# A change to a kernel

A Trainium2 kernel in raw Bass. Each change is traced through the code before it is run; then its result is given, and at the end why.

## The inputs

The reference program's inputs, by name, type and shape:

~~~text
x: float32 [8, 64, 256]
ctx_1024: float32 [8, 1024, 256]
mask_BxSxS2_ik1: int32 [8, 64, 1024]
L0_xattn_w_q: float32 [256, 256]
L0_xattn_w_k: float32 [256, 256]
L0_xattn_w_v: float32 [256, 256]
L0_xattn_w_o: float32 [256, 256]
L0_xattn_b_q: float32 [256]
L0_xattn_b_k: float32 [256]
L0_xattn_b_v: float32 [256]
L0_xattn_b_o: float32 [256]
L0_attn_log_dt: float32 [256, 1]
L0_attn_inv_w_real: float32 [256, 16]
L0_attn_w_imaginary: float32 [256, 16]
L0_attn_B: float32 [256, 16, 2]
L0_attn_P: float32 [1, 256, 16, 2]
L0_attn_C: float32 [256, 16, 2]
L0_attn_D: float32 [256]
L0_ffn_keys: float32 [16, 256]
L0_ffn_w1: float32 [16, 1024, 256]
L0_ffn_b1: float32 [16, 1024]
L0_ffn_w2: float32 [16, 256, 1024]
L0_ffn_b2: float32 [16, 256]
L0_ffn_rw: float32 [16, 256]
L0_ffn_rb: float32 [16]
L1_xattn_gamma: float32 [256]
L1_xattn_beta: float32 [256]
L1_attn_W_in: float32 [1024, 256]
L1_attn_W_out: float32 [256, 512]
L1_attn_W_sB: float32 [16, 512]
L1_attn_W_sC: float32 [16, 512]
L1_attn_W_sD1: float32 [128, 512]
L1_attn_W_sD2: float32 [512, 128]
L1_attn_conv_w: float32 [512, 1, 4]
L1_attn_conv_b: float32 [512]
L1_attn_A_param: float32 [512, 16]
L1_attn_D_param: float32 [512]
L1_ffn_gate_w: float32 [8, 256]
L1_ffn_wg: float32 [8, 128, 256]
L1_ffn_wu: float32 [8, 128, 256]
L1_ffn_wd: float32 [8, 256, 128]
L1_ffn_sg: float32 [128, 256]
L1_ffn_su: float32 [128, 256]
L1_ffn_sd: float32 [256, 128]
~~~

## The kernel

This version passes the check below. Parts that the changes do not touch are left out, as marked.

~~~python
from contextlib import ExitStack
import concourse.bass as bass
import numpy as np
from concourse import mybir
F32 = mybir.dt.float32
F32R = mybir.dt.float32r
I32 = mybir.dt.int32
ACT = mybir.ActivationFunctionType
ALU = mybir.AluOpType
AX = mybir.AxisListType
P = 128
B, S, D = 8, 64, 256
KEYS = 1024
TOK = B * S
TC = TOK // P
DC = D // P
KC = KEYS // P
HEADS, DH = 16, 16
HPC = HEADS // DC
PAIRS, PAIR_W = HPC // 2, 2 * DH
EPS = 1e-5
NSTATE, MODES = 16, 5
E0, TOP0, F0 = 16, 4, 1024
# ... lines 24 to 44 left out
FW = 3 * D
EARLY_F, EARLY_HI = 7, 6
SPLIT1_AT = {GROUPS * m + g: 3 * (m - 1) + (g - 1) // 2 for m in (1, 2) for g in (1, 3, 5)}
LAYERS = 6
# ... lines 49 to 55 stand in the diff
HALF_B = B // 2
SPLIT_ROWS = 2
A_BANKS, LOW_BANK, BC_BANK = ((2, 2, 3, 3), (4, 5, 6, 7)), 0, 1
A_FIRST = (3, 0, 1, 2)
A_SECOND = (0, 1, 3, 2)
X1_BANKS = (4, 5)
UP_BANKS, LAST_UP_BANKS, DOWN_BANKS, TURN_BANK = (0, 1, 7, 3), (0, 1, 7), (4, 5), 6
EARLY_BANKS, ROUTE_BANKS = (7, 6, 7, 7), (7, 6, 7, 6)
LOGIT_BANKS, SQUARE_BANK = (2, 4, 5, 0), 1
# ... lines 65 to 71 stand in the diff
    for name, width in widths:
# ... lines 73 to 81 stand in the diff
    ("wo", DC * D), ("log_dt", DC), ("inv_w", DC * NSTATE), ("w_im", DC * NSTATE), ("B", DC * NSTATE * 2),
    ("P", DC * NSTATE * 2), ("C", DC * NSTATE * 2), ("D", DC), ("keys", DC * E0), ("rw", DC * E0),
    ("b1", E0 * FC), ("w_in", DC * 2 * DI), ("w_sbc", CC * 2 * NSTATE), ("w_sd1", CC * DISCR), ("w_sd2", DI),
    ("conv_w", CC * KER), ("conv_b", CC), ("a_param", CC * NSTATE), ("d_param", CC), ("w_out", CC * D),
    ("gate_w", DC * ROUTED1)])
ROWS, ROWS_W = columns([("bv", D), ("bo", D), ("gamma", D), ("beta", D), ("rb", E0)])
def part(tile, layout, name):
    a, b = layout[name]
    return tile[:, a:b]
class Order:
    def __init__(self, eng, sem):
        self.eng, self.sem, self.count = eng, sem, 0
    def mark(self, ins):
        self.count += 1
        ins.then_inc(self.sem, 1)
    def settle(self):
        self.eng.wait_ge(self.sem, self.count)
    def step(self, ins):
        self.mark(ins)
        self.settle()
def over(ap, n, axis):
    ap = ap.unsqueeze(axis)
    shape = list(ap.shape)
    shape[axis] = n
    return ap.broadcast_to(shape)
def build(nc, d, out):
    ctx = ExitStack()
    with ctx:
        names = set()
        def sem(name):
            assert name not in names
            names.add(name)
            return ctx.enter_context(nc.semaphore(name))
        base = -(-nc.sbuf_base // 64) * 64
        place = {"common": base, "stage": base + STAGE_AT, "phase": base + PHASE_AT}
        ends = {"common": place["stage"], "stage": place["phase"], "phase": base + PLAN_END}
        def sb(region, name, shape, dt=F32):
            width = int(np.prod(shape[1:])) * 4
            at = place[region]
            place[region] = at + -(-width // 64) * 64
# ... lines 122 to 128 stand in the diff
        b2 = sb("common", "b2", [E0, D])
        X = sb("common", "X", [P, TC, D])
        xn = sb("common", "xn", [P, TC, D])
        xnT = sb("common", "xnT", [P, DC, TOK])
        stats = sb("common", "stats", [P, TC, 6])
        moments = sb("common", "moments", [P, TC, 2])
        vareps = sb("common", "vareps", [P, TC])
        rstd = sb("common", "rstd", [P, TC])
        taps = sb("common", "taps", [P, B, DC])
        key_sum = sb("common", "key_sum", [P, DC, E0])
        key_sq = sb("common", "key_sq", [P, DC, E0])
        stat2 = sb("common", "stat2", [P, TC, 4])
        exp_a = sb("common", "exp_a", [P, CC * NSTATE])
        ident_r = sb("common", "ident_r", [P, P], F32R)
        ident = part(table, TABLE, "ident")
        ones = part(table, TABLE, "ones")
        raw_at = [place["stage"], place["stage"] + EW * 4]
        staged = [sb("stage", f"raw{k + 1}", [P, EW]) for k in range(2)]
        place["stage"] = base + STAGE_AT
        ctx_hi, ctx_lo, ctx_raw = [], [], []
        for k in range(2):
            ctx_hi.append(sb("stage", f"ctx_hi{k}", [P, DC, KEYS], F32R))
            ctx_raw.append(nc.alloc_sbuf_tensor_at(f"ctx_raw{k}", [P, DC, KEYS], F32, offset=place["stage"]))
            ctx_lo.append(sb("stage", f"ctx_lo{k}", [P, DC, KEYS], F32R))
        top = place["phase"]
        s4g = [sb("phase", f"s4_g{k}", [P, MODES, DC * NSTATE]) for k in range(6)]
        s4p = sb("phase", "s4_p", [P, 8, MODES * DC, NSTATE])
        s4 = {n: sb("phase", "s4_" + n, [P, DC * NSTATE]) for n in ("wr", "wi", "ew")}
        s4v = sb("phase", "s4_v", [P, 7, DC * NSTATE])
        s4t = sb("phase", "s4_t", [P, DC * NSTATE])
        s4s = sb("phase", "s4_s", [P, 14, MODES, DC])
        s4dt = sb("phase", "s4_dt", [P, DC])
        s4l = [sb("phase", f"s4_l{k}", [P, B, DC, MODES]) for k in range(2)]
        w_kv = [[sb("phase", f"w_{n}_{part_of}", [P, DC, D], F32R) for part_of in ("hi", "lo")] for n in "kv"]
        k_split = [sb("phase", f"k_split{k}", [P, 2, KEYS // 2], F32R) for k in range(2)]
        k_rows = [sb("phase", f"k_rows{k}", [P, KEYS]) for k in range(KEY_SLOTS)]
        k_pair = [sb("phase", f"k_pair{k}", [P, KEYS], F32R) for k in range(KEY_SLOTS)]
        V = sb("phase", "V", [P, KC, D])
# ... lines 167 to 172 stand in the diff
        negmax = [sb("phase", f"negmax{k}", [P, 1]) for k in range(2)]
        sums = [sb("phase", f"sums{k}", [P, PAIRS]) for k in range(DC)]
        inv_sums = [sb("phase", f"inv_sums{k}", [P, PAIRS]) for k in range(DC)]
        inv_diag = sb("phase", "inv_diag", [P, PAIRS, P])
        own = sb("phase", "own", [P, 2, S])
        attn = sb("phase", "attn", [P, DC, P])
        place["phase"] = top
        tap_diag = sb("phase", "tap_diag", [P, DC, B, P])
        raw_at += [place["phase"] + EW * 4 * k for k in range(3)]
        raw_at = raw_at[-1:] + raw_at[:-1]
        raw = staged + [sb("phase", f"raw{k % WB}", [P, EW]) for k in range(3, WB + 1)]
        raw = raw[-1:] + raw[:-1]
        mid_at = place["phase"]
        mid_hi = [sb("phase", f"mid_hi{k}", [P, P], F32R) for k in range(HB)]
        mid_lo = [sb("phase", f"mid_lo{k}", [P, P], F32R) for k in range(HB)]
        mid = [nc.alloc_sbuf_tensor_at(f"mid{k}", [P, P], F32, offset=mid_at + k * P * 4) for k in range(HB)]
        xT = [sb("phase", f"xT{k}", [P, DC, P]) for k in range(2)]
        y_tile = [sb("phase", f"y_tile{k}", [P, D]) for k in range(YB)]
        logits = sb("phase", "logits", [P, TC, E0])
        sumsq = sb("phase", "sumsq", [P, TC])
        largest = sb("phase", "largest", [P, TC, 8])
        above = sb("phase", "above", [P, TC, E0])
        tied = sb("phase", "tied", [P, TC, E0])
        more = sb("phase", "more", [P, TC])
        rb = sb("phase", "rb", [P, E0])
        best = sb("phase", "best", [P, TC])
        gate = sb("phase", "gate", [P, TC, E0])
        gateT = sb("phase", "gateT", [E0, TC, P])
        nth = sb("phase", "nth", [P, TC, E0])
        past = sb("phase", "past", [P, E0, TOP0 - 1])
        extra = sb("phase", "extra", [P, E0])
        extra_sum = sb("phase", "extra_sum", [P, E0])
        shift = sb("phase", "shift", [P, E0])
        shifted = sb("phase", "shifted", [P, TC, E0])
        slot = sb("phase", "slot", [P, TC, E0])
        slot_f = sb("phase", "slot_f", [P, TC, TOP0])
        ended = sb("phase", "ended", [1, OVER, E0])
        owner_f = sb("phase", "owner_f", [1, OVER])
        assert place["phase"] <= top + 72 * 1024, place["phase"] - top
        place["phase"] = top + 72 * 1024
        aliased = place["phase"]
        x_rows = sb("phase", "x_rows", [P, TILES - HOT, D])
        w2_hi = [sb("phase", f"w2_hi{k}", [P, EW // 2], F32R) for k in range(2)]
        hot = [nc.alloc_sbuf_tensor_at(f"hot{i}", [P, TC, P], F32, offset=place["phase"] - (i + 1) * TC * P * 4) for i in range(HOT)]
        chosen = sb("phase", "chosen", [P, TC, TOP0, E0])
        gate_of = sb("phase", "gate_of", [P, TC, TOP0, E0])
        w2_lo = [nc.alloc_sbuf_tensor_at(f"w2_lo{k}", [P, EW // 2], F32R, offset=at + EW * 2) for k, at in enumerate(raw_at)]
        rel = sb("phase", "rel", [P, LAST, TC, TOP0])
        inside = sb("phase", "inside", [P, LAST, TC, TOP0])
        row_of = sb("phase", "row_of", [P, LAST, TC])
        share = sb("phase", "share", [P, LAST, TC])
        spreadT = [sb("phase", f"spreadT{k}", [P, TC, P]) for k in range(LAST)]
        place["phase"] = aliased + (X_PIECES[2] - HOT) * D * 4
        spread = [sb("phase", f"spread{k}", [P, TC, P]) for k in range(LAST)]
        place["phase"] = aliased
        y_rows = sb("phase", "y_rows", [P, TC * TOP0, D])
        place["phase"] = aliased
        squares = sb("phase", "squares", [P, TC, D])
        place["phase"] = aliased + 8 * 1024
        conv_act = sb("phase", "conv_act", [P, DC, TOK])
        place["common"], common_end = base, place["common"]
        zero = sb("common", "zero", [P, TILES * D // 8])
        inc = sb("common", "inc", [P, P])
        picked = sb("common", "picked", [P, E0, TC + 2])
        afresh = sb("common", "afresh", [P, E0, TC + 2])
        sel = sb("common", "sel", [P, TC, E0])
        passed = sb("common", "passed", [P, E0, TC + 2])
        pos = sb("common", "pos", [P, TC, E0])
        by_tile = sb("common", "by_tile", [P, E0])
        first_row = sb("common", "first_row", [P, E0])
        over_row = sb("common", "over_row", [P, E0])
        restart = sb("common", "restart", [P, TC, E0])
        earlier = sb("common", "earlier", [P, P + 1])
# ... lines 246 to 252 stand in the diff
        bc_rows = nc.dram_tensor("bc_rows", (2, NSTATE, TOK), F32, kind="Internal").ap()
        x_slots = nc.dram_tensor("x_slots", (TILES * P, D), F32, kind="Internal").ap()
        y_slots = nc.dram_tensor("y_slots", (TILES * P, D), F32, kind="Internal").ap()
        place["phase"] = top
        place["stage"] = base + STAGE_AT
        mask = [sb("phase", f"mask{k}", [P, KEYS], I32) for k in range(2)]
        ctxT2, ctxN2 = [], []
        for p in range(TC):
            ctxT2.append(sb("phase" if p else "stage", f"ctxT2{p}", [P, 2, DC, KEYS]))
            if p == TC - 1:
                mask_at = place["phase"]
                mask += [sb("phase", f"mask{q}", [P, KEYS], I32) for q in range(2, TC)]
                assert mask_at >= aliased + (X_PIECES[2] - HOT) * D * 4 and place["phase"] <= aliased + (TILES - WB + 2 - HOT) * D * 4
            ctxN2.append(sb("phase" if p else "stage", f"ctxN2{p}", [P, 2, KC, D]))
        probs2 = [sb("phase", f"probs2{k}", [P, KEYS]) for k in range(2)]
        probsT2 = [sb("phase", "probsT20", [P, KC, P])]
        mask_add = [nc.alloc_sbuf_tensor_at(f"mask_add{p}", [P, KEYS], F32R, offset=(mask_at + (p - 2) * KEYS * 4 if p >= 2 else top + p * KEYS * 4))
                    for p in range(TC)]
        place["phase"] = top
        probsT2.append(sb("phase", "probsT21", [P, KC, P]))
        place["phase"] = top
        place["stage"] = base + STAGE_AT
        BCbc = sb("phase", "BCbc", [P, 2, NSTATE, TOK])
        Bbc, Cbc = BCbc[:, 0], BCbc[:, 1]
        aT = sb("phase", "aT", [P, CC, TOK])
        gT = sb("phase", "gT", [P, CC, TOK])
        delta = sb("phase", "delta", [P, CC, TOK])
        drive = sb("phase", "drive", [P, CC, TOK])
        gated_sum = sb("phase", "gated_sum", [P, TOK])
        units = {"conv": place["phase"]}
        a_pad = sb("phase", "a_pad", [P, CC, B, S + KER - 1])
        a_last = [a_pad[:].rearrange("p c b s -> p (c b s)")[:, k * TOK:(k + 1) * TOK] for k in range(KER - 1)]
        conv_acc = sb("phase", "conv_acc", [P, CC, TOK])
        units["end"] = place["phase"]
        bc = sb("stage", "bc", [2 * NSTATE, TOK])
        lowT = sb("stage", "lowT", [P, TOK])
        acc = lowT
        inject = [sb("stage", f"inject{k}", [P, GS, TOK]) for k in range(2)]
# ... lines 291 to 297 stand in the diff
        raw_at1 += [unit("late", k) for k in range(2)]
        hi_at1 = [unit("conv", k) for k in range(5)] + [unit("first", 1)] + [unit("late", k) for k in (2, 3, 4)]
        wf = [nc.alloc_sbuf_tensor_at(f"wf{n}", [P, FW], F32, offset=raw_at1[n]) for n in range(E1)]
        f_lo = [nc.alloc_sbuf_tensor_at(f"f_lo{n}", [P, FW], F32R, offset=raw_at1[n]) for n in range(E1)]
        f_hi = [nc.alloc_sbuf_tensor_at(f"f_hi{n}", [P, FW], F32R, offset=hi_at1[n]) for n in range(E1)]
        place["phase"] = top + NSTATE * TOK * 4
        x1_hi = sb("phase", "x1_hi", [P, DC, TOK], F32R)
        x1_lo = sb("phase", "x1_lo", [P, DC, TOK], F32R)
        act_f = [sb("phase", f"act_f{k}", [P, TOK]) for k in range(FB)]
        hid_f = [sb("phase", f"hid_f{k}", [P, TOK]) for k in range(FB)]
        hid_hi = [sb("phase", f"hid_hi{k}", [P, TOK], F32R) for k in range(FB)]
        hid_lo = [sb("phase", f"hid_lo{k}", [P, TOK], F32R) for k in range(FB)]
        assert place["phase"] <= top + 2 * NSTATE * TOK * 4
        place["phase"] = unit("late", 5)
        logits1 = sb("phase", "logits1", [P, TC, ROUTED1])
        above1 = sb("phase", "above1", [P, TC, ROUTED1, ROUTED1])
        tied1 = sb("phase", "tied1", [P, TC, ROUTED1, ROUTED1])
        rank1 = sb("phase", "rank1", [P, TC, ROUTED1])
        best1 = sb("phase", "best1", [P, TC])
        gate1 = sb("phase", "gate1", [P, TC, E1])
        banks = ctx.enter_context(nc.psum_tensor("banks", [P, 8, 512], F32))
        def pb(i):
            return banks[:, i, :] if isinstance(i, int) else banks[:, bass.ds(i, 1), :].rearrange("p a n -> p (a n)")
        def two(i):
            return banks[:, 2 * i:2 * i + 2, :].rearrange("p a n -> p (a n)")
        loaded = {n: sem("loaded_" + n) for n in ("x", "first", "table", "later", "rows", "b2")}
# ... lines 324 to 326 left out
        dve_step, pool_step = sem("dve_step"), sem("pool_step")
# ... lines 328 to 331 left out
        q_done, q_hi_ready, q_lo_ready, heads_ready = sem("q_done"), sem("q_hi_ready"), sem("q_lo_ready"), sem("heads_ready")
# ... lines 333 to 343 left out
        front_turned, front_before = heads_ready, STACKS * B
# ... lines 345 to 414 left out
        def piece_at(b, step, last=False):
# ... lines 416 to 422 left out
        def _(sp):
            sp.dma_start(X[:], d["x"].rearrange("(c p) n -> p c n", p=P)).then_inc(loaded["x"], 16)
            sp.dma_start(table[:], d["table"]).then_inc(loaded["table"], 16)
            sp.dma_start(first[:], d["first"]).then_inc(loaded["first"], 16)
            sp.dma_start(ctx_raw[0][:], d["ctxT"][0]).then_inc(ctx_loaded, 16)
            sp.dma_start(rows[:], d["rows"]).then_inc(loaded["rows"], 16)
            sp.dma_start(later[:], d["later"]).then_inc(loaded["later"], 16)
            sp.dma_start(b2[:], d["b2"]).then_inc(loaded["b2"], 16)
            def load_queries(b):
                for z in range(4):
                    sp.dma_start(q_rows[PAIR_W * z:PAIR_W * (z + 1)],
                                 q_parts[z // 2, :, b * S:(b + 1) * S].rearrange("(r q) s -> q r s", q=PAIR_W)).then_inc(q_landed, 16)
# ... lines 435 to 439 left out
            def load_keys(b, c):
                for r in range(PAIRS):
# ... lines 442 to 444 left out
                    for z in range(2):
                        sp.dma_start(k_rows[i % KEY_SLOTS][64 * z:64 * (z + 1)], k_parts[c][:, PAIR_W * r:PAIR_W * (r + 1), :])\
                            .then_inc(k_landed[i % KEY_SLOTS], 16)
            for c in range(DC):
                sp.wait_ge(q_lo_ready, c + 1)
                sp.dma_start(q_parts[:, c * P:(c + 1) * P, :].rearrange("h p n -> p h n"), q_split[:, :, c, :].bitcast(F32)).then_inc(q_stored, 16)
# ... lines 451 to 458 left out
            def batch(b):
                store_keys(piece_at(b, KEYS_AT), 4 * b + 4, 1, 1)
                load_keys(b, 1)
                sp.wait_ge(heads_ready, STACKS * b + STACKS)
# ... lines 463 to 496 left out
            sp.dma_start(x_slots.rearrange("(p a) n -> p (a n)", p=P).rearrange("p (k n) -> p k n", k=8), over(zero[:], 8, 1))\
# ... lines 498 to 542 left out
            for k, landed in enumerate((rows_landed, c_landed)):
                for g in range(SPLIT_ROWS):
                    sp.dma_start(BCbc[:, k, GS * g:GS * (g + 1), :], over(bc_rows[k, GS * g:GS * (g + 1), :], P, 0)).then_inc(landed[g], 16)
            for g in range(SPLIT_ROWS, GROUPS):
                sp.dma_start(BCbc[:, :, GS * g:GS * (g + 1), :], over(bc_rows[:, GS * g:GS * (g + 1), :], P, 0)).then_inc(rows_landed[g], 16)
# ... lines 548 to 555 left out
        def _(pool):
            order = Order(pool, pool_step)
            def rstd_of(k, t):
                pool.wait_ge(var_ready, norm_of(k, t))
                nc.gpsimd.tensor_tensor(rstd[:, t:t + 1], vareps[:, t:t + 1], part(table, TABLE, "minus_half")[:, 0:1], ALU.pow)\
                    .then_inc(rstd_ready, 1)
            def split_heads(b):
                pool.wait_ge(q_landed, 64 * b + 64)
                for g in range(STACKS):
                    if not (isinstance(b, int) and b == 0):
# ... lines 566 to 572 stand in the diff
                    pool.wait_ge(scores_done, 8 * b + (i - 3))
                nc.gpsimd.tensor_copy(k_pair[i % KEY_SLOTS][:], k_rows[i % KEY_SLOTS][:]).then_inc(odd_ready, 1)
            def diagonals(b, c):
                pool.wait_ge(inverted, DC * b + (c + 1))
                if not (isinstance(b, int) and b == 0 and c == 0):
                    pool.wait_ge(quarter_done, 8 * b + (PAIRS * c - 3))
                nc.gpsimd.tensor_tensor(inv_diag[:], over(ident, PAIRS, 1), over(inv_sums[c][:], P, 2), ALU.mult)\
# ... lines 580 to 585 left out
            def filter_taps():
# ... lines 587 to 590 left out
                def modes(name):
                    return over(part(table, TABLE, name), N, 2)
                def poles(ap):
                    return over(ap, MODES, 1)
                def by_state(ap):
                    return over(ap, NSTATE, 2)
                pool.wait_ge(s4_exp, 2)
                pool.wait_ge(loaded["later"], 16)
                w3 = {n: s4[n][:].rearrange("p (c n) -> p c n", c=DC) for n in s4}
                im3 = part(later, LATER, "w_im").rearrange("p (c n) -> p c n", c=DC)
# ... lines 601 to 622 left out
                pair = {n: part(later, LATER, n).rearrange("p (n two) -> p n two", two=2) for n in ("B", "C", "P")}
# ... lines 624 to 658 left out
                for k in range(8):
                    tt(Z[k], s4p[:, k, :, 0].rearrange("p (m c) -> p m c", m=MODES), over(s4dt[:], MODES, 1), mul)
                yield
                cr, ci = (over(part(table, TABLE, n), DC, 2) for n in ("cr", "ci"))
# ... lines 663 to 686 left out
                one = part(table, TABLE, "minus_one").rearrange("p (m c) -> p m c", m=MODES)
# ... lines 688 to 699 left out
                for name, k in (("alpha", 0), ("beta", 1)):
                    for c in range(DC):
                        tt(s4l[k][:, :, c, :], over(Z[k][:, :, c], B, 1),
                           part(table, TABLE, name).rearrange("p (l m) -> p l m", l=B), mul)
# ... lines 704 to 707 left out
                nc.gpsimd.tensor_tensor(taps[:, 0, :], taps[:, 0, :], part(later, LATER, "D"), add).then_inc(taps_ready, 1)
                pool.wait_ge(taps_ready, 1)
                for c in range(DC):
                    nc.gpsimd.tensor_tensor(tap_diag[:, c], over(ident, B, 1), over(taps[:, :, c], P, 2), mul).then_inc(diag_made, 1)
# ... lines 712 to 717 stand in the diff
                                        w_kv[j][0][:].bitcast(F32), ALU.subtract).then_inc(w_lo_ready, 1)
            context_low(0, 0, range(1))
            split_heads(0)
# ... lines 721 to 752 left out
            order.step(nc.gpsimd.tensor_copy(ident_r[:], ident))
            pool.wait_ge(x_updated, 1)
            nc.gpsimd.memset(zero[:], 0.0).then_inc(pads_ready, 1)
            keys3 = part(later, LATER, "keys").rearrange("p (c e) -> p c e", c=DC)
            rw3 = part(later, LATER, "rw").rearrange("p (c e) -> p c e", c=DC)
# ... lines 758 to 780 left out
            def rstd_of_pair(p):
                pool.wait_ge(pair_var_ready, p + 1)
                nc.gpsimd.tensor_tensor(stat2[:, p, 3:4], stat2[:, p, 2:3], part(table, TABLE, "minus_half")[:, 0:1], ALU.pow)\
# ... lines 784 to 813 left out
            for h, cols in enumerate(HALVES):
                pool.wait_ge(first_tap, CC * (h + 1))
                pool.wait_ge(a_ready, h + 1)
                for k in range(KER - 1):
                    y, weighted = lagged(conv_acc[:, CC - 1, cols], a_last[k][:, cols], k)
                    ins = nc.gpsimd.tensor_tensor(y, y, weighted, ALU.add)
# ... lines 820 to 823 left out
            def injected(m):
                for g in range(GROUPS):
# ... lines 826 to 832 left out
                    nc.gpsimd.tensor_tensor(inject[g % 2][:], Bbc[:, GS * g:GS * (g + 1), :],
                                            over(drive[:, m, :], GS, 1), ALU.mult).then_inc(inject_ready, 1)
# ... lines 835 to 857 left out
        def _(act):
            def transposed(k):
                act.wait_ge(xt_done, 2 * k - 1)
                nc.scalar.activation(xnT[:, 0, :], pb(0), ACT.Copy).then_inc(xt0_ready, 1)
            def token_high(k, in_banks, to, ready, low_ready):
# ... lines 863 to 866 left out
                nc.scalar.activation(xnT[:, 0, :], pb(in_banks[0]), ACT.Copy).then_inc(xt0_ready, 1)
# ... lines 868 to 871 left out
            def key_rows(b, i):
                act.wait_ge(k_landed[i % KEY_SLOTS], 64 * b + (64 if i >= KEY_SLOTS else 32))
                if i >= KEY_SLOTS or not (isinstance(b, int) and b == 0):
                    act.wait_ge(scores_done, 8 * b + (i - 3))
                nc.scalar.activation(k_pair[i % KEY_SLOTS][:], k_rows[i % KEY_SLOTS][:], ACT.Copy).then_inc(even_ready, 1)
            def key_piece(piece, n, c, half, bank=4):
# ... lines 878 to 880 left out
                nc.scalar.activation(k_split[(2 * c + half) % 2][:, 0, :], pb(bank), ACT.Identity,
                                     bias=part(first, FIRST, "bk")[:, c:c + 1]).then_inc(k_hi_ready, 1)
            def batch(b, par, last):
                for i in range(8):
# ... lines 885 to 893 left out
                    nc.scalar.activation(probs[i % 2][:], two(i % 2), ACT.Exp, bias=negmax[i % 2][:], scale=0.25,
# ... lines 895 to 905 left out
                                     ACT.Copy).then_inc(pt1_ready, 1)
            act.wait_ge(loaded["first"], 16)
            for j, n in enumerate(("wk", "wv")):
                nc.scalar.activation(w_kv[j][0][:], part(first, FIRST, n).rearrange("p (c n) -> p c n", c=DC), ACT.Copy)\
# ... lines 910 to 918 stand in the diff
            act.wait_ge(loaded["later"], 16)
            nc.scalar.activation(s4dt[:], part(later, LATER, "log_dt"), ACT.Exp).then_inc(s4_exp, 1)
            nc.scalar.activation(s4["ew"][:], part(later, LATER, "inv_w"), ACT.Exp).then_inc(s4_exp, 1)
            key_rows(0, 0)
# ... lines 923 to 929 left out
            for c in range(DC):
                nc.scalar.activation(xnT[:, c, 0:FRONT], pb(c)[:, 0:FRONT], ACT.Copy).then_inc(front_ready, 1)
# ... lines 932 to 935 left out
            nc.scalar.activation(xnT[:, 0, FRONT:], pb(0)[:, FRONT:], ACT.Copy).then_inc(xt0_ready, 1)
# ... lines 937 to 939 left out
            def take_tokens(p, first, banks):
                act.wait_ge(early_turned, first + p + 1)
                nc.scalar.activation(xnT[:, :, p * P:(p + 1) * P], pb(banks[p])[:, 0:DC * P].rearrange("p (c n) -> p c n", c=DC),
# ... lines 943 to 949 left out
            b1 = part(later, LATER, "b1")
# ... lines 951 to 967 left out
            for i in range(TILES):
# ... lines 969 to 974 left out
                for u in range(UNITS):
# ... lines 976 to 983 left out
                    nc.scalar.activation(to, held, ACT.Gelu, bias=b1[:, bass.ds(at + u, 1)]).then_inc(gelu_done, 1)
# ... lines 985 to 993 left out
            def weights2(p):
# ... lines 995 to 998 left out
                nc.scalar.activation(probs2[k][:], two(k), ACT.Exp, bias=stat2[:, p, 0:1], scale=1.0 / 16,
# ... lines 1000 to 1014 left out
            def take_turned(cols, k):
                act.wait_ge(early_turned, 2 * TC + k + 1)
                for c in range(DC):
                    nc.scalar.activation(xnT[:, c, cols], pb(c)[:, cols], ACT.Copy).then_inc(early_ready, 1)
            def tap_first(h, m):
                act.wait_ge(ag_done, CC + m + 1 if h else (m | 1) + 1)
                nc.scalar.activation(conv_acc[:, m, HALVES[h]], a_held(h, m), ACT.Identity, scale=conv_w[:, m, KER - 1:KER],
                                     bias=part(later, LATER, "conv_b")[:, m:m + 1]).then_inc(first_tap, 1)
# ... lines 1023 to 1040 left out
            nc.scalar.activation(xnT[:, 0, TOK - P:TOK], pb(0)[:, TOK - P:TOK], ACT.Copy).then_inc(xt0_ready, 1)
# ... lines 1042 to 1050 left out
            nc.scalar.activation(exp_a[:], part(later, LATER, "a_param"), ACT.Exp, scale=-1.0).then_inc(expa_ready, 1)
# ... lines 1052 to 1062 left out
            def log_of_step(m):
                act.wait_ge(exp_soft, m + 1)
                nc.scalar.activation(drive[:, m, :], drive[:, m, :], ACT.Ln, bias=ones[:, 0:1]).then_inc(soft_ready, 1)
# ... lines 1066 to 1125 left out
        def _(dve):
            order = Order(dve, dve_step)
# ... lines 1128 to 1148 left out
            def transposed(k):
                dve.wait_ge(xt_done, 2 * k)
                nc.vector.tensor_copy(xnT[:, 1, :], pb(1)).then_inc(xt1_ready, 1)
            def token_low(k, in_banks, high, high_ready, to, ready):
                for c in range(DC):
                    dve.wait_ge(high_ready, c + 1)
                    nc.vector.tensor_tensor(to[:, c, :], pb(in_banks[c]), high[:, c, :].bitcast(F32), ALU.subtract).then_inc(ready, 1)
# ... lines 1156 to 1169 stand in the diff
                dve.wait_ge(k_hi_ready, n)
                nc.vector.scalar_tensor_tensor(split[:, 1, :], pb(bank), bk[:, c:c + 1], split[:, 0, :].bitcast(F32), ALU.add, ALU.subtract)\
                    .then_inc(piece_taken, 1)
            def value_piece(piece, b, v):
# ... lines 1174 to 1176 left out
                nc.vector.tensor_tensor(V[:, 2 * v:2 * v + 2, :], pb(4).rearrange("p (k n) -> p k n", k=2), over(bv, 2, 1), ALU.add)\
# ... lines 1178 to 1188 left out
            def gather(b, par, c):
# ... lines 1190 to 1197 left out
                nc.vector.tensor_reduce(attn[:, c, par * S:(par + 1) * S], own[:].rearrange("p h s -> p s h"),
# ... lines 1199 to 1240 left out
            dve.wait_ge(loaded["rows"], 16)
            dve.wait_ge(xn_ready, norm_of(1, TC - 1))
            nc.vector.tensor_tensor(X[:], X[:], over(part(rows, ROWS, "bo"), TC, 1), ALU.add).then_inc(tile_added, 1)
# ... lines 1244 to 1273 left out
            nc.vector.tensor_copy(xnT[:, 1, FRONT:], pb(1)[:, FRONT:]).then_inc(xt1_ready, 1)
# ... lines 1275 to 1329 left out
            def centre():
                nc.vector.tensor_tensor(logits[:], logits[:], over(largest[:, :, 0], E0, 2), ALU.subtract).then_inc(centred, 1)
# ... lines 1332 to 1336 left out
            def one_hot(i):
                nc.vector.tensor_tensor(hot[i][:], over(pos[:, :, i], P, 2), over(inc[:], TC, 1), ALU.is_equal).then_inc(sel_ready, 1)
# ... lines 1339 to 1359 left out
            def gates():
# ... lines 1361 to 1364 left out
                nc.vector.tensor_tensor(gate[:], gate[:], over(best[:], E0, 2), ALU.mult).then_inc(gate_ready, 1)
# ... lines 1366 to 1485 left out
            nc.vector.tensor_copy(xnT[:, 1, TOK - P:TOK], pb(1)[:, TOK - P:TOK]).then_inc(xt1_ready, 1)
# ... lines 1487 to 1567 left out
            def centre_logits():
# ... lines 1569 to 1571 left out
                nc.vector.tensor_tensor(logits1[:], raw_logits, over(best1[:], ROUTED1, 2), ALU.subtract).then_inc(centred1, 1)
                nc.vector.memset(gate1[:], 1.0).then_inc(gate1_ready, 1)
            def route():
# ... lines 1575 to 1577 left out
                order.step(nc.vector.tensor_tensor(logits1[:], logits1[:], over(best1[:], ROUTED1, 2), ALU.mult))
# ... lines 1579 to 1621 left out
        def _(pe):
            def mm(o, lhsT, rhs, start, stop):
                return nc.tensor.matmul(o, lhsT, rhs, start=start, stop=stop)
            def weights(tile, layout, name, parts):
                return part(tile, layout, name).rearrange("p (c n) -> p c n", c=parts)
            def keep_running(bank, times):
                for _ in range(times):
                    mm(pb(bank), ident, later[:, 0:512], True, True)
            def transpose_tokens(k, tiles=range(TC), early=None, in_banks=(0, 1)):
                for t in tiles:
                    pe.wait_ge(xn_ready, norm_of(k, t))
                    for c in range(DC):
                        done = nc.tensor.transpose(pb(in_banks[c])[:, t * P:(t + 1) * P], xn[:, t, c * P:(c + 1) * P], ident)
                        if early and t == tiles[-1] and c == DC - 1:
                            done.then_inc(early, 1)
                        if t == TC - 1:
                            done.then_inc(xt_done, 1)
# ... lines 1639 to 1650 stand in the diff
                for n, (x, y) in enumerate(passes):
                    last = mm(o, x, y, n == 0, n == len(passes) - 1)
                return last
            def project_keys(piece, b, par, c, half, bank=4):
# ... lines 1655 to 1667 left out
            def turn(b, i):
                pe.wait_ge(exp_done, 8 * b + (i + 1))
                for half in range(2):
                    if not (isinstance(b, int) and b == 0 and i == 0):
                        pe.wait_ge(pt1_ready if half else pt0_ready, 8 * b + i)
                    for k in range(KC // 2):
                        kc = half * (KC // 2) + k
                        last = nc.tensor.transpose(pb(5 + half)[:, k * P:(k + 1) * P],
                                                   probs[i % 2][:, kc * P:(kc + 1) * P], ident)
                    last.then_inc(t_done, 1)
            def weigh(b, c, q):
                pe.wait_ge(piece_taken, piece_at(b, VALUES_AT[q], isinstance(b, int) and b == B - 1))
                if q == 0:
# ... lines 1681 to 1685 left out
                    for j in range(PAIRS):
                        mm(pb(7)[PAIR_W * j:PAIR_W * (j + 1), P:2 * P], part(table, TABLE, "pick"), inv_diag[:, j, :], True, True)
                for kc in (2 * q, 2 * q + 1):
                    for j in range(PAIRS):
                        at = c * P + PAIR_W * j
                        last = mm(pb(7)[PAIR_W * j:PAIR_W * (j + 1), 0:P], V[:, kc, at:at + PAIR_W],
                                  probsT[c][:, kc, j, :], kc == 0, kc == KC - 1)
                last.then_inc(quarter_done, 1)
            def project_out(n):
                pe.wait_ge(attn_ready, 4 * n + 4)
                wo = weights(later, LATER, "wo", DC)
                for c in range(DC):
                    last = mm(pb(7)[:, 256:512], attn[:, c, :], wo[:, c, :], c == 0, c == DC - 1)
# ... lines 1699 to 1707 left out
            def batch(b, par, last, tile=None):
                later_one = not (isinstance(b, int) and b == 0)
                for i in range(8):
# ... lines 1711 to 1713 left out
                    pe.wait_ge(heads_ready, STACKS * b + (g + 1))
# ... lines 1715 to 1717 left out
                    for half in range(2):
                        done = mm(pb(2 * (i % 2) + half), q_pair[:, i], k_pair[i % KEY_SLOTS][:, half * 512:(half + 1) * 512], True, True)
# ... lines 1720 to 1741 left out
            pe.wait_ge(loaded["later"], 16)
# ... lines 1743 to 1845 left out
            def count_rows():
# ... lines 1847 to 1849 left out
                mm(pb(3)[:, 0:E0 * (TC + 1)], ones, passed[:, :, 0:TC + 1], False, True).then_inc(counted, 1)
# ... lines 1851 to 1882 left out
            def begin_sums():
                pe.wait_ge(gateT_ready, 1)
                pe.wait_ge(loaded["b2"], 16)
# ... lines 1886 to 2006 left out
            for m in range(CC):
                mm(pb(2 + m), w_sd2[:, m * P:(m + 1) * P], lowT[:], True, True).then_inc(step_done, 1)
# ... lines 2009 to 2015 left out
            def sum_states(m, g):
# ... lines 2017 to 2022 left out
                for s in range(GS):
                    last = mm(pb(Y_BANK), ident, shown[g % 2][:, s, :], g == 0 and s == 0, g == GROUPS - 1 and s == GS - 1)
# ... lines 2025 to 2028 left out
            w_out = weights(later, LATER, "w_out", CC).rearrange("p c n -> p (c n)")
            def project_out1(m, last):
                pe.wait_ge(gated_ready, 2 * m + 2)
                for t in range(TC):
                    done = mm(pb(6 + t // 2)[:, (t % 2) * D:(t % 2 + 1) * D], gated_sum[:, t * P:(t + 1) * P],
# ... lines 2034 to 2039 left out
            for t in range(TC):
                last = mm(pb(6 + t // 2)[:, (t % 2) * D:(t % 2 + 1) * D], ident, X[:, t, :], t % 2 == 0, False)
# ... lines 2042 to 2062 left out
            def down1(n):
# ... lines 2064 to 2069 left out
                for t in range(TC):
                    tok = slice(t * P, (t + 1) * P)
                    hi, lo, w_hi_, w_lo_ = hid_hi[k][:, tok], hid_lo[k][:, tok], f_hi[n][:, 2 * D:3 * D], f_lo[n][:, 2 * D:3 * D]
                    for i, (h, w) in enumerate(((hi, w_hi_), (hi, w_lo_), (lo, w_hi_))):
                        last = mm(pb(down_bank1(n) + t // 2)[:, (t % 2) * D:(t % 2 + 1) * D], h, w, i == 0, i == 2)
# ... lines 2075 to 2079 left out
            gate_w = weights(later, LATER, "gate_w", DC)
            for t in range(TC):
                for c in range(DC):
                    last = mm(pb(6)[:, t * ROUTED1:(t + 1) * ROUTED1], xnT[:, c, t * P:(t + 1) * P], gate_w[:, c, :],
# ... lines 2084 to 2090 left out
def _tables():
    t = np.zeros((P, TABLE_W), np.float32)
    def put(name, value):
        a, b = TABLE[name]
        t[:, a:b] = np.asarray(value, np.float64).reshape(P, b - a) if np.ndim(value) > 1 else value
    p = np.arange(P)
# ... lines 2097 to 2103 stand in the diff
    omega[MODES - 1] = -1.0
    put("ar", (2 * (1 - omega)).real)
    put("ai", (2 * (1 - omega)).imag)
    put("cr", (1 + omega).real)
    put("ci", (1 + omega).imag)
    often = np.array([1, 2, 2, 2, 1]) * 2 / B
    turn = 2 * np.pi * np.outer(np.arange(B), np.arange(MODES)) / B
    put("alpha", (often * np.cos(turn)).ravel())
    beta = -often * np.sin(turn)
    beta[:, [0, MODES - 1]] = 0
    put("beta", beta.ravel())
    put("ones", np.ones(P))
    put("minus_half", np.full(TC, -0.5))
    put("minus_one", np.full(DC * MODES, -1.0))
    return t
def _layouts(x, ctx_1024, mask_BxSxS2_ik1, **w):
    g = {k: np.asarray(v) for k, v in w.items()}
    def rows_in(m):
        m = m.reshape(m.shape[0] // P, P, -1)
        return np.ascontiguousarray(m.transpose(1, 0, 2)).reshape(P, -1)
    def weight(name):
        return rows_in(g[name].T)
    def side(layout, values):
        return np.ascontiguousarray(np.concatenate([values[n].reshape(P, -1) for n in layout], axis=1))
    out = {"x": np.asarray(x).reshape(TOK, D)}
    ctx = np.asarray(ctx_1024)
    out["ctxT"] = np.ascontiguousarray(ctx.transpose(0, 2, 1).reshape(B, DC, P, KEYS).transpose(0, 2, 1, 3))
# ... lines 2131 to 2138 stand in the diff
    out["later"] = side(LATER, {
        "wo": weight("L0_xattn_w_o"), "log_dt": rows_in(g["L0_attn_log_dt"]), "inv_w": rows_in(g["L0_attn_inv_w_real"]),
        "w_im": rows_in(g["L0_attn_w_imaginary"]), "B": rows_in(g["L0_attn_B"]), "P": rows_in(g["L0_attn_P"][0]),
        "C": rows_in(g["L0_attn_C"]), "D": rows_in(g["L0_attn_D"]), "keys": weight("L0_ffn_keys"),
        "rw": weight("L0_ffn_rw"), "b1": np.ascontiguousarray(b1), "w_in": weight("L1_attn_W_in"),
        "w_sbc": rows_in(sbc.T), "w_sd1": weight("L1_attn_W_sD1"), "w_sd2": weight("L1_attn_W_sD2"),
        "conv_w": rows_in(g["L1_attn_conv_w"]), "conv_b": rows_in(g["L1_attn_conv_b"]),
        "a_param": rows_in(g["L1_attn_A_param"]), "d_param": rows_in(g["L1_attn_D_param"]),
        "w_out": weight("L1_attn_W_out"), "gate_w": weight("L1_ffn_gate_w")})
    row = np.concatenate([g["L0_xattn_b_v"], g["L0_xattn_b_o"], g["L1_xattn_gamma"], g["L1_xattn_beta"], g["L0_ffn_rb"]])
    out["rows"] = np.ascontiguousarray(np.broadcast_to(row, (P, ROWS_W)))
    out["b2"] = g["L0_ffn_b2"]
    w1 = g["L0_ffn_w1"].transpose(0, 2, 1).reshape(E0, DC, P, F0).transpose(0, 2, 1, 3).reshape(E0, P, -1)
    w2 = g["L0_ffn_w2"].transpose(0, 2, 1).reshape(E0, FC, P, D).transpose(0, 2, 1, 3).reshape(E0, P, -1)
    out["w0"] = np.ascontiguousarray(np.concatenate([w1, w2], axis=2))
    up = np.stack([np.concatenate([g["L1_ffn_wg"], g["L1_ffn_sg"][None]]),
                   np.concatenate([g["L1_ffn_wu"], g["L1_ffn_su"][None]])], axis=1)
    up = up.transpose(0, 3, 1, 2).reshape(E1, DC, P, 2, P).transpose(0, 2, 3, 1, 4).reshape(E1, P, -1)
    down = np.concatenate([g["L1_ffn_wd"], g["L1_ffn_sd"][None]]).transpose(0, 2, 1)
    out["w1"] = np.ascontiguousarray(np.concatenate([up, down], axis=2))
    return out
def kernel(**inputs):
# ... lines 2161 to 2169 left out
    return r.results[0]["out"].reshape(B, S, D)
~~~

## The check

Each version is built for the chip and then run in the instruction-level simulator with its race detector on. The run must end, and the outputs must be finite and agree with the reference within bounds. A version can fail by a data race, a semaphore race, a deadlock, NaN or inf, wrong values, a read of memory that it has not written, or a refusal by the build. The simulator fills memory that was never written with NaN and refuses most reads of bytes that still belong to an earlier tile.

## Change 1, to the kernel above

~~~diff
--- before.py
+++ after.py
@@ -49,7 +49,7 @@
 Q_BANKS, FIRST_BANKS = (2, 3), (4, 7, 5)
 KEYS_AT, VALUES_AT = 0, (1, 2, 5, 6)
 NEXT_KEYS_AT, NEXT_KEYS = (3, 4, 7), ((0, 0), (0, 1), (1, 0))
-KEY_SLOTS, KEY_PAIRS, COPIES = 4, D // PAIR_W, 4
+KEY_SLOTS, KEY_PAIRS, COPIES, LAID_OUT = 4, D // PAIR_W, 4, 3
 UNITS1 = CC * GROUPS
 HELD_BANKS, Y_BANK, GATE_BANK = (0, 2), 2, 3
 HALVES = (slice(0, TOK // 2), slice(TOK // 2, TOK))
@@ -65,7 +65,6 @@
 FRONT_BANKS, REST_BANK, BACK_BANKS = (4, 5), 6, (2, 3, 0)
 FRONT = (TC - 1) * P
 STACKS = D // 64
-EARLY_END = 8 * 1024
 STAGE_AT, PHASE_AT, PLAN_END = 51 * 1024, 83 * 1024, 207 * 1024
 def columns(widths):
     at, out = 0, {}
@@ -73,9 +72,9 @@
         out[name] = (at, at + width)
         at += width
     return out, at
-FIRST, FIRST_W = columns([("wq", DC * D), ("bq", DC), ("wk", DC * D), ("bk", DC), ("wv", DC * D)])
+FIRST, FIRST_W = columns([("wq", DC * 2 * D), ("bq", STACKS), ("wk", DC * D), ("bk", DC), ("wv", DC * D)])
 TABLE, TABLE_W = columns([
-    ("ident", P), ("heads", 2), ("pick", PAIR_W), ("before0", E0 * E0),
+    ("ident", P), ("quad", 4), ("pick", PAIR_W), ("before0", E0 * E0),
     ("before1", ROUTED1 * ROUTED1), ("ar", MODES), ("ai", MODES), ("cr", MODES), ("ci", MODES),
     ("alpha", B * MODES), ("beta", B * MODES), ("ones", P), ("minus_half", TC), ("minus_one", DC * MODES)])
 LATER, LATER_W = columns([
@@ -122,7 +121,6 @@
             assert place[region] <= ends[region], (name, region, place[region] - ends[region])
             return nc.alloc_sbuf_tensor_at(name, shape, dt, offset=at)
         first = sb("common", "first", [P, FIRST_W])
-        place["common"] = base + EARLY_END
         table = sb("common", "table", [P, TABLE_W])
         later = sb("common", "later", [P, LATER_W])
         rows = sb("common", "rows", [P, ROWS_W])
@@ -167,6 +165,9 @@
         q_split = nc.alloc_sbuf_tensor_at("q_split", [P, 2, DC, TOK], F32R, offset=place["phase"])
         probs = [sb("phase", f"probs{k}", [P, KEYS]) for k in range(2)]
         probsT = [sb("phase", f"probsT{k}", [P, KC, PAIRS, P]) for k in range(DC)]
+        heads_of = sb("phase", "heads_of", [P, 2])
+        wq_c = sb("phase", "wq_c", [P, DC, D])
+        bq_c = sb("phase", "bq_c", [P, DC])
         q_rows = sb("phase", "q_rows", [P, KEY_PAIRS, S])
         q_pair = sb("phase", "q_pair", [P, KEY_PAIRS, 2, S], F32R)
         negmax_raw = [sb("phase", f"negmax_raw{k}", [P, 1]) for k in range(2)]
@@ -246,7 +247,7 @@
         slots = sb("common", "slots", [P, TC * TOP0], I32)
         owner = sb("common", "owner", [1, OVER], I32)
         gate_top = sb("common", "gate_top", [P, TC, TOP0])
-        assert place["common"] <= base + EARLY_END
+        assert place["common"] <= base + FIRST_W * 4
         place["common"] = common_end
         q_parts = nc.dram_tensor("q_parts", (2, D, TOK), F32, kind="Internal").ap()
         k_parts = nc.dram_tensor("k_parts", (DC, 2, P, KEYS), F32, kind="Internal").ap()
@@ -291,7 +292,7 @@
         shown = [sb("stage", f"shown{k}", [P, GS, TOK]) for k in range(2)]
         units["stage"], units["first"], units["late"] = place["stage"], base, top
         assert place["stage"] + 3 * FW * 4 <= ends["stage"] and units["end"] + 3 * FW * 4 <= ends["phase"]
-        assert units["conv"] + 5 * FW * 4 <= units["end"] and 2 * FW * 4 <= EARLY_END
+        assert units["conv"] + 5 * FW * 4 <= units["end"] and 2 * FW <= FIRST_W
         def unit(name, n):
             return units[name] + n * FW * 4
         raw_at1 = [unit("end", k) for k in range(3)] + [unit("stage", 0), unit("stage", 1), unit("first", 0), unit("stage", 2)]
@@ -566,7 +567,7 @@
                         pool.wait_ge(scores_done, 8 * b + (2 * g - 6))
                     nc.gpsimd.tensor_tensor(
                         q_pair[:, 2 * g:2 * g + 2], over(q_rows[:, 2 * g:2 * g + 2, :], 2, 2),
-                        over(over(part(table, TABLE, "heads"), S, 2), 2, 1), ALU.mult).then_inc(heads_ready, 1)
+                        over(over(heads_of[:], S, 2), 2, 1), ALU.mult).then_inc(heads_ready, 1)
             def key_rows(b, i):
                 pool.wait_ge(k_landed[i % KEY_SLOTS], 64 * b + (64 if i >= KEY_SLOTS else 32))
                 if b or i >= KEY_SLOTS:
@@ -712,6 +713,12 @@
             pool.wait_ge(loaded["table"], 16)
             for t in range(TC):
                 rstd_of(1, t)
+            quad, bq = part(table, TABLE, "quad"), part(first, FIRST, "bq").rearrange("p (c g) -> p c g", c=DC)
+            order.step(nc.gpsimd.tensor_tensor(heads_of[:], quad[:, 0:2], quad[:, 2:4], ALU.add))
+            pool.wait_ge(loaded["first"], 16)
+            for g in range(2):
+                order.step(nc.gpsimd.tensor_copy(bq_c[64 * g:64 * (g + 1), :], bq[64 * g:64 * (g + 1), :, g]))
+            assert order.count == LAID_OUT
             for j, n in enumerate(("wk", "wv")):
                 pool.wait_ge(w_hi_ready, j + 1)
                 nc.gpsimd.tensor_tensor(w_kv[j][1][:], part(first, FIRST, n).rearrange("p (c n) -> p c n", c=DC),
@@ -910,9 +917,10 @@
                     .then_inc(w_hi_ready, 1)
             transposed(1)
             context_high(0, 0)
+            act.wait_ge(pool_step, LAID_OUT)
             for c in range(DC):
                 act.wait_ge(q_done, c + 1)
-                nc.scalar.activation(q_split[:, 0, c, :], pb(Q_BANKS[c]), ACT.Identity, bias=part(first, FIRST, "bq")[:, c:c + 1])\
+                nc.scalar.activation(q_split[:, 0, c, :], pb(Q_BANKS[c]), ACT.Identity, bias=bq_c[:, c:c + 1])\
                     .then_inc(q_hi_ready, 1)
             for n, (c, half) in enumerate(NEXT_KEYS):
                 key_piece(n + 1, n + 1, c, half, FIRST_BANKS[n])
@@ -1156,14 +1164,18 @@
                 nc.vector.tensor_copy(xnT[:, 1, :], pb(in_banks[1])).then_inc(xt1_ready, 1)
             dve.wait_ge(loaded["x"], 16)
             layer_norm(1)
+            dve.wait_ge(loaded["first"], 16)
+            order.mark(nc.vector.tensor_copy(wq_c[:].rearrange("p c (g n) -> p c g n", g=STACKS),
+                                             part(first, FIRST, "wq").rearrange("p (c g n) -> p c g n", c=DC, g=STACKS)[:, :, :, 0:64]))
             transposed(1)
             dve.wait_ge(ctx_hi_ready, DC)
             nc.vector.tensor_tensor(ctx_lo[0][:, 1, :], ctx_raw[0][:, 1, :], ctx_hi[0][:, 1, :].bitcast(F32), ALU.subtract).then_inc(ctx_lo_ready, 1)
-            bq, bk, bv = part(first, FIRST, "bq"), part(first, FIRST, "bk"), part(rows, ROWS, "bv")
+            bk, bv = part(first, FIRST, "bk"), part(rows, ROWS, "bv")
             dve.wait_ge(loaded["first"], 16)
+            dve.wait_ge(pool_step, LAID_OUT)
             for c in range(DC):
                 dve.wait_ge(q_hi_ready, c + 1)
-                nc.vector.scalar_tensor_tensor(q_split[:, 1, c, :], pb(Q_BANKS[c]), bq[:, c:c + 1], q_split[:, 0, c, :].bitcast(F32),
+                nc.vector.scalar_tensor_tensor(q_split[:, 1, c, :], pb(Q_BANKS[c]), bq_c[:, c:c + 1], q_split[:, 0, c, :].bitcast(F32),
                                                ALU.add, ALU.subtract).then_inc(q_lo_ready, 1)
             def key_piece(n, c, half, bank=4):
                 split = k_split[(2 * c + half) % 2]
@@ -1639,12 +1651,12 @@
             pe.wait_ge(loaded["table"], 16)
             transpose_tokens(1)
             pe.wait_ge(loaded["first"], 16)
-            wq = weights(first, FIRST, "wq", DC)
+            pe.wait_ge(dve_step, 1)
             pe.wait_ge(xt0_ready, 1)
             pe.wait_ge(xt1_ready, 1)
             for c in range(DC):
                 for i in range(DC):
-                    last = mm(pb(Q_BANKS[c]), wq[:, i, c * P:(c + 1) * P], xnT[:, i, :], i == 0, i == DC - 1)
+                    last = mm(pb(Q_BANKS[c]), wq_c[:, i, c * P:(c + 1) * P], xnT[:, i, :], i == 0, i == DC - 1)
                 last.then_inc(q_done, 1)
             def three(o, a, b):
                 passes = [(a[x][i], b[y][i]) for i in range(DC) for x, y in ((0, 0), (0, 1), (1, 0))]
@@ -2097,7 +2109,7 @@
     put("ident", np.eye(P))
     pick = p[None, :PAIR_W] // DH == p[:, None] // S
     put("pick", pick)
-    put("heads", p[:, None] % PAIR_W // DH == np.arange(2))
+    put("quad", p[:, None] % 64 // DH == np.arange(4))
     for name, n in (("before0", E0), ("before1", ROUTED1)):
         put(name, (np.arange(n)[None, :] < np.arange(n)[:, None]).ravel())
     omega = np.exp(-2j * np.pi * np.arange(MODES) / B)
@@ -2131,8 +2143,8 @@
     out["ctxN"] = np.ascontiguousarray(ctx.reshape(B, KC, P, D).transpose(0, 2, 1, 3))
     out["mask"] = np.asarray(mask_BxSxS2_ik1).reshape(TOK, KEYS)
     out["first"] = side(FIRST, {
-        "wq": weight("L0_xattn_w_q"), "wk": weight("L0_xattn_w_k"), "wv": weight("L0_xattn_w_v"),
-        "bq": rows_in(g["L0_xattn_b_q"]), "bk": rows_in(g["L0_xattn_b_k"])})
+        "wq": weight("L0_xattn_w_q").reshape(P, DC, STACKS, 1, 64).repeat(2, axis=3), "wk": weight("L0_xattn_w_k"), "wv": weight("L0_xattn_w_v"),
+        "bq": g["L0_xattn_b_q"].reshape(STACKS, 1, 64).repeat(2, axis=1).reshape(STACKS, P).T, "bk": rows_in(g["L0_xattn_b_k"])})
     out["table"] = _tables()
     b1 = g["L0_ffn_b1"].reshape(E0, FC, P).transpose(2, 0, 1)
     sbc = np.concatenate([g["L1_attn_W_sB"], g["L1_attn_W_sC"]], axis=0)
~~~

### Trace

1. The hunks in order.
 - `LAID_OUT = 3` is added and `EARLY_END` is dropped.
 - `FIRST`: wq doubles to 1024 columns and bq grows from 2 to 4 columns. `TABLE`: "heads" (2) becomes "quad" (4).
 - `table` now follows `first` directly.
 - New phase tensors `heads_of`, `wq_c` and `bq_c` sit between `probsT` and `q_rows`.
 - Two asserts are rewritten with `FIRST_W`.
 - Pool: `split_heads` reads `heads_of`. Three `order.step` instructions write `heads_of` and `bq_c`.
 - ACT: waits `pool_step` >= 3 and takes its bias from `bq_c`.
 - DVE: a marked copy writes `wq_c`, and the q low part reads `bq_c` after `pool_step` >= 3.
 - PE: waits `dve_step` >= 1 and reads `wq_c`.
 - Host: "quad", wq with each 64-column block repeated, and bq per stack.

2. Layout of wq. `weight(...)` is [128, 512]. `reshape(P, DC, STACKS, 1, 64).repeat(2, axis=3)` gives [128, 2, 4, 2, 64], which is 1024 columns as `FIRST` says. On the chip `"p (c g n) -> p c g n", c=DC, g=STACKS` gives n = 128, and `[:, :, :, 0:64]` takes the first of the two copies. The output view of `wq_c` is [128, 2, 4, 64]. Element (c, g, n) lands at column 64g+n of chunk c, which is the original wq. PE's `wq_c[:, i, c * P:(c + 1) * P]` therefore has the old values and the same F32 dtype. `STACKS` is defined above `FIRST`, so the name exists.

3. Layout of bq. The host gives column s, partition p = b[64s + p%64]. Pool views it as [p, c, g] with s = 2c+g. For g=0, partitions 0..63: b[128c+p]. For g=1, partitions 64..127: b[128c+64+(p-64)] = b[128c+p]. That equals the old `rows_in` layout. Both copies have shape [64, 2] and start at partition 0 or 64, with input and output on the same partitions. All 128 partitions of `bq_c` are written.

4. heads. "quad" is 1 where (p%64)//16 == j. Adding columns 0:2 to 2:4 gives column 0 = 1 for blocks 0 and 2, and column 1 = 1 for blocks 1 and 3. The old mask p%32//16 == j gives the same: p=40 → old 0; new 40//16=2 → column 0. In `split_heads` the view `over(over(heads_of[:], S, 2), 2, 1)` has the shape it had from the table.

5. Common space, to be summed since the region may be tight. `first` is 2054*4 = 8216, padded to 8256; the old start of `table` was 8192, so the rest moves by 64 bytes. From the asserts and list lengths E1 = 9 and ROUTED1 = 8; CC = 4 and DISCR = 128 are inferred from the operands.
 - `table` 726*4 → 2944, the same padded size as 724*4.
 - `later` 5292*4 → 21184; `rows` 4160; `b2` 1024.
 - X, xn, xnT 12288; stats to taps 384; key_sum to ident_r 1088.
 Total 51328 against 51*1024 = 52224. It fits with 896 bytes left.

6. Phase space. Bytes: the s4 group 11648, `w_kv` 8192, `k_split` 8192, `k_rows` and `k_pair` 32768, V 8192, `probs` 8192, `probsT` 32768: 109952. New tensors 64+2048+64 = 2176, then `q_rows` 2048, `q_pair` 4096, the small scalars 512, `inv_diag` 2048, `own` 512, `attn` 1024. Total 122368 against 124*1024 = 126976. It fits. `q_split` still aliases exactly the two `probs` buffers (8192 bytes), so it does not reach the new tensors.

7. Aliases over the moved phase tensors. Do later-phase writers reach `q_rows`..`attn` at their new addresses before their last reads? Those buffers all feed the final `attn` product and so X. Pool's routing part begins behind `x_updated`; the waits of other expert-phase writers are partly left out. `wq_c` and `bq_c` have their last reads at the start, before the attention batches. No printed early writer reaches past top+109952.

8. Aliases over `first`. The overlay begins at `base` and was bounded by 8192; the new bound is 8216, so the assert holds. The next question is liveness: bk moved from byte 4104 to 6160 and wv now ends at 8216, where earlier nothing of `first` lay. If TILES is 31, `by_tile` (6144) and `earlier` (about 6592) now overlay bk and wv. wv is last read by ACT and Pool in the `w_kv` split at the start. bk is read through the attention. `by_tile` by its name belongs to the routing, which comes after attention. The writers of `by_tile` and `earlier` are left out, so a small doubt stays. `2 * FW <= FIRST_W` is 1536 <= 2054, true.

9. Pool's order and waits. `loaded["table"]` is waited before quad is read, and `loaded["first"]` before bq. Three steps give `order.count` 3, if no step comes earlier; the assert would stop the build otherwise. Each step waits for its own completion, so `heads_of` is finished before `split_heads(0)` reads it. The Trainium skill (GPSIMD Engine Reference) says consecutive Pool instructions are no barrier between cores, but here the semaphore waits close that, and the partitions are the same as well.

10. ACT and DVE reading `bq_c`. Both wait `pool_step` >= 3, and only Pool increments it, so the third completion is required. The bias and the pointer scalar are [128, 1] SBUF operands, legal for both. The DVE's own `bq` name is gone, and its one printed use is changed.

11. PE reading `wq_c`. Does `dve_step` >= 1 mean the copy is done? That holds if the copy is the first marked DVE instruction. `layer_norm(1)` runs before it and its body is left out; had it used `order`, the value 1 would come too early. PE also waits `xt1_ready` >= 1, which `transposed(1)` increments on DVE after the copy. The Trainium skill (TensorE page) calls the DVE queue strict FIFO; its VectorE page says the next op does not start until the pipe is empty, but also that this DRAIN is no data-visibility fence. So the mark is the clean guard and the FIFO only a second one. Nothing printed in the DVE block marks earlier.

12. Deadlock. PE issues `transpose_tokens(1)` before waiting on `dve_step`. DVE needs `rstd` from Pool for `layer_norm(1)`; Pool issues `rstd_of(1, t)` before the new steps. DVE's copy needs only `loaded["first"]`, an unconditional DMA. ACT waits on Pool after `context_high`; Pool's three steps precede its `w_hi_ready` wait and need only DMAs. ACT issues the `w_kv` copies before that wait. No cycle.

13. Weighing. Values, space, initial writes and waits all close. The riskiest new access is PE's read of `wq_c`; it is closed by `pe.wait_ge(dve_step, 1)` with the DVE `order.mark`, backed by `xt1_ready`. Remaining doubt: unseen marks in `layer_norm`, and unseen early writers of the overlay on `first`. The forecast is that the version passes.

Verdict before the run: it passes the check (chance of passing: 82 in 100).

### Result

The version passed the check. It also gave the right result on a Trainium2 chip.

## Why change 1 passed

A near version failed with a data race:

~~~text
RaceCondition: Serialization hazard (Pool instruction with Q7 core 4 reading SBUF partitions 64-79 then Pool instruction with Q7 core 0 reading SBUF partitions 64-79): the earlier instruction is Pool instruction #10 and engine Pool is only synchronized with Pool instructions through #7 when the current instruction issues; two Q7 cores both reading, or both writing, the same 16 SBUF partitions at the same time can corrupt data and hang the Pool engine (seen on trn2 hardware). Make the Pool engine wait for the earlier instruction's completion before it issues the current one.
Earlier instruction:
[cut]
~~~

From that version to this one:

~~~diff
--- before.py
+++ after.py
@@ -715,9 +715,8 @@
                 rstd_of(1, t)
             quad, bq = part(table, TABLE, "quad"), part(first, FIRST, "bq").rearrange("p (c g) -> p c g", c=DC)
-            order.mark(nc.gpsimd.tensor_tensor(heads_of[:], quad[:, 0:2], quad[:, 2:4], ALU.add))
+            order.step(nc.gpsimd.tensor_tensor(heads_of[:], quad[:, 0:2], quad[:, 2:4], ALU.add))
             pool.wait_ge(loaded["first"], 16)
             for g in range(2):
-                order.mark(nc.gpsimd.tensor_copy(bq_c[64 * g:64 * (g + 1), :], bq[64 * g:64 * (g + 1), :, g]))
-            order.settle()
+                order.step(nc.gpsimd.tensor_copy(bq_c[64 * g:64 * (g + 1), :], bq[64 * g:64 * (g + 1), :, g]))
             assert order.count == LAID_OUT
             for j, n in enumerate(("wk", "wv")):
~~~

The place that could most easily break is Pool's two half-height copies. `heads_of` is made over 128 partitions from start 0, so Q7 core 4 reads partitions 64-79. The copy for `g = 1` reads `bq[64 * g:64 * (g + 1), :, g]`, which starts at partition 64. Cores are counted from the operand's start, so core 0 reads 64-79 there. Without a wait the two cores may read those partitions together.

The near version used `order.mark` on all three instructions and one `order.settle()` after them. Its message names this pattern: core 4 on 64-79, then core 0 on 64-79, with Pool synchronized only through #7. Instruction #10 is likely the `heads_of` add; its text is cut. The `g = 0` copy starts at 0, keeps the full-height mapping and does not clash.

Here `order.step(nc.gpsimd.tensor_tensor(heads_of[:], ...))` waits for completion before either copy issues. The step on the `g = 1` copy likewise finishes it before the full-height `w_kv` subtraction, where core 4 would read 64-79; the near version's final settle covered that place too.

The rule, that two cores must not both read the same 16 partitions at once, comes from the message. The GPSIMD page gives its base: consecutive Pool instructions are no barrier between cores.

The trace in hindsight. The deciding step is 9: "Each step waits for its own completion", together with its citation that consecutive Pool instructions are no barrier between cores. It stops short of the real danger. Its "the partitions are the same as well" holds for `heads_of` into `split_heads`, but the `g = 1` copy starts at partition 64 and puts core 0 where core 4 had been reading. Step 13 named PE's read of `wq_c` as the riskiest access instead.

Recounted, 51328 of 52224 bytes and 122368 of 126976 bytes are right. Steps 7, 8 and 11 rested on left-out lines: the overlay writers and the body of `layer_norm`. The simulator's pass and the right chip result leave no fault seen from them.

To carry over. When Pool instructions are added that start at different partitions, count the Q7 cores from each operand's start, and check that Pool waits for the earlier instruction to complete wherever two different cores touch the same 16 partitions, two reads included.
